# A change to a kernel

A Trainium2 kernel in raw Bass. Each change is traced through the code before it is run; then its result is given, and at the end why.

## The inputs

From the reference program:

~~~python
kernel_name = 'mk_early_fusion_embed_d2_tok_img1024_r4_2883b9'
~~~

The reference program's inputs, by name, type and shape:

~~~text
x: float32 [32, 96, 96, 3]
x_txt: int32 [32, 32]
L0_tok_W_proj: float32 [256, 768]
L0_tok_b_proj: float32 [256]
L0_tok_pos_emb: float32 [36, 256]
L0_txt_weights: float32 [1026, 256]
L0_attn_ln_gamma: float32 [256]
L0_attn_ln_beta: float32 [256]
L0_attn_Wq: float32 [32, 32]
L0_attn_bq: float32 [32]
L0_attn_Wk: float32 [32, 32]
L0_attn_bk: float32 [32]
L0_attn_Wv: float32 [32, 32]
L0_attn_bv: float32 [32]
L0_attn_Wp: float32 [32, 32]
L0_attn_u_bias: float32 [8, 32]
L0_attn_v_bias: float32 [8, 32]
L0_attn_Wo: float32 [256, 256]
L0_attn_bo: float32 [256]
L0_ffn_w1: float32 [1024, 256]
L0_ffn_conv_w: float32 [1024, 1, 3]
L0_ffn_conv_b: float32 [1024]
L0_ffn_w2: float32 [256, 1024]
L1_attn_qkv_w: float32 [48, 256]
L1_attn_qkv_b: float32 [48]
L1_attn_proj_w: float32 [256, 256]
L1_attn_proj_b: float32 [256]
L1_ffn_Wr: float32 [8, 256]
L1_ffn_br: float32 [8]
L1_ffn_W1: float32 [8, 1024, 256]
L1_ffn_b1: float32 [8, 1024]
L1_ffn_W2: float32 [8, 256, 1024]
L1_ffn_b2: float32 [8, 256]
~~~

## The kernel

This version passes the check below. Parts that the changes do not touch are left out, as marked.

~~~python
import numpy as np
import concourse.bass as bass
from concourse import mybir
from contextlib import ExitStack
F32 = mybir.dt.float32
BF16 = mybir.dt.bfloat16
I32 = mybir.dt.int32
U32 = mybir.dt.uint32
ALU = mybir.AluOpType
ACT = mybir.ActivationFunctionType
AX = mybir.AxisListType
RED = bass.bass_isa.ReduceOp
P = 128
B, S_IMG, S_TXT = 32, 36, 32
S = S_IMG + S_TXT
NTOK = B * S
D = 256
C = D // P
TILES = NTOK // P
PAIRS = TILES // 2
LN_STEPS = PAIRS + 1
HALF = 6
HALVES = ((0, 2 * HALF), (2 * HALF, TILES))
PARTS = (HALVES, tuple((t, min(t + 2, TILES)) for t in range(0, TILES, 2)), HALVES, HALVES)
# ... lines 25 to 27 left out
EGN = B // EG * S_IMG
NTXT = B * S_TXT
TAB = S_TXT + 2
H, DH = 8, 32
HC = H // C
DEEP = 4
SCORE_LAG = 4
LAG = 6
# ... lines 36 to 38 left out
FJ = FF // P
GB = 4
GN = GB * S
GROUPS = B // GB
# ... lines 43 to 45 left out
MAX_TILES = (NTOK + E * (P - 1)) // P
ON_POOL = 8
EPS = 1e-5
MAGIC = 1.5 * 2.0 ** 23
PSUM_W = 512
WE = C * FF + FJ * D
# ... lines 52 to 63 stand in the diff
def wait(e, sem, v):
    if isinstance(v, int) and v <= 0:
        return
    e.wait_ge(sem, v)
def program(nc, a, out):
    ctx = ExitStack()
    with ctx:
# ... lines 71 to 99 left out
        ident = sb("ident", [P, P])
        identb = sb("identb", [P, P], BF16)
        onesf = sb("onesf", [P, P])
# ... lines 103 to 120 left out
        convw = sb("convw", [P, FJ * 3])
# ... lines 122 to 174 left out
        x1 = [r.take([2 * D]) for _ in range(2)]
# ... lines 176 to 179 left out
        qdiag = [*(r.take([P]) for _ in range(TILES - 1)), last_tile[1]]
# ... lines 181 to 201 left out
        diag = r.take([len(PE_CHUNKS), 3, P])
        fo = [r.take([C, GN]) for _ in range(2)]
        ziT = yT_t[:, 0:NTOK].bitcast(BF16).rearrange("p (c n) -> p c n", c=C)
        rsb = yT_t[:, NTOK:2 * NTOK]
# ... lines 206 to 247 left out
        zeros = Region(moe_w, RAW_SLOT * WE, (RAW_SLOT + 1) * WE).take([MAX_TILES // 3 * D])
# ... lines 249 to 259 left out
        ps = ctx.enter_context(nc.psum_tensor("ps", [P, 8, PSUM_W], F32))
# ... lines 261 to 263 left out
        (pool_past, sync_past, ld_emb, ld_txt, ld_ln, ld_at, ld_w12, ld_ff, ld_a1, ld_pj, ld_rt, ld_b2, ld_pe,
         ld_moe, ld_moe5, ld_moe467,
         consts, iotas, txt_step, posb_ok, emb_mm, emb_out, txt_mm, txt_out,
         ln_tokps, ln_tok, ln_bn, ln_ba, ln_mv, ln_ve, ln_rstd, ln_z, ln_zT, ln_out,
         q_z, q_amax, q_step, q_inv, q_scaled, q_mul, q_diag, q_bps,
         wq_abs, wq_sum, wq_mean, wq_inv, wq_a, wq_b, wq_done, pj_done) = [sem(n) for n in (
             "pool_past sync_past ld_emb ld_txt ld_ln ld_at ld_w12 ld_ff ld_a1 ld_pj ld_rt ld_b2 ld_pe "
             "ld_moe ld_moe5 ld_moe467 "
             "consts iotas txt_step posb_ok emb_mm emb_out txt_mm txt_out "
             "ln_tokps ln_tok ln_bn ln_ba ln_mv ln_ve ln_rstd ln_z ln_zT ln_out "
             "q_z q_amax q_step q_inv q_scaled q_mul q_diag q_bps "
             "wq_abs wq_sum wq_mean wq_inv wq_a wq_b wq_done pj_done").split()]
        (at_bias, at_pbps, at_pbd, at_wvops, at_wvo, at_turn, at_free, at_vps, at_v, at_posps, at_posp, at_cps, at_s,
         at_mx, at_sub, at_p, at_pTps, at_pT, at_ctxps, at_rz, at_ctx, at_res, at_ones) = [
             sem(n) for n in (
                 "at_bias at_pbps at_pbd at_wvops at_wvo at_turn at_free at_vps at_v at_posps at_posp at_cps at_s "
                 "at_mx at_sub at_p at_pTps at_pT at_ctxps at_rz at_ctx at_res at_ones").split()]
        (ff_pad, ff_diag, ff_cv, ff_mm, ff_u, ff_t1, ff_t2, ff_s, ff_av, ff_mx, ff_tps, ff_scale, ff_dgs, ff_ips, ff_sps, ff_mr, ff_mul, ff_si, ff_ops, ff_fo, ff_res) = [sem(n) for n in (
             "ff_pad ff_diag ff_cv ff_mm ff_u ff_t1 ff_t2 ff_s ff_av ff_mx ff_tps ff_scale "
# ... lines 283 to 286 left out
        (z_kept, rt_c, rt_lgps, rt_lg, rt_step, rt_cntps, rt_pos, rt_te, rt_pps, rt_cb, sc_zero, sc_rows,
         mo_b1, mo_xTps, mo_xT, mo_hps, mo_ha, mo_hb, mo_yps, mo_y,
         fin_add, fin_pool, fin_pool_out, fin_out, st_zero) = [
            sem(n) for n in (
                "z_kept rt_c rt_lgps rt_lg rt_step rt_cntps rt_pos rt_te rt_pps rt_cb sc_zero sc_rows "
                "mo_b1 mo_xTps mo_xT mo_hps mo_ha mo_hb mo_yps mo_y "
                "fin_add fin_pool fin_pool_out fin_out st_zero").split()]
# ... lines 294 to 299 left out
        fin_in = [sem(f"fin_in{i}") for i in range(GATH)]
        block = ctx.enter_context(nc.Block())
        def tokps(par):
            return ps[:, par, :]
        def zTps(par):
# ... lines 305 to 316 stand in the diff
            return g * len(DVE_CHUNKS) + sum(c <= j for c in DVE_CHUNKS)
        def batches(part, order):
            for s in range(-1, B + LAG + 1):
                for name, lag in order:
                    if name in ("first", "second", "quant", "features"):
                        part[name](s)
                    elif 0 <= s - lag < B:
                        part[name](s - lag)
        def first_of(s):
# ... lines 326 to 332 left out
            if r == 3 and g - 2 in range(PAIRS - 1):
                return [("ln", g - 2, 0)]
# ... lines 335 to 345 left out
        steps = B + LAG + 1
        for s in range(-1, steps):
            for use in (*first_of(s), *((("ctxT", s - LAG),) if 0 <= s - LAG < B else ()), *second_of(s)):
                turns[use] = len(turns)
        for u in range(PAIRS - 1, LN_STEPS):
            turns["ln", u, 0] = len(turns)
        @block.sync
        def _(sp):
# ... lines 354 to 366 left out
            for t, n in ((convw, "conv_w"), (convb, "conv_b")):
                sp.dma_start(t[:, :], a[n]).then_inc(ld_ff, 16)
# ... lines 369 to 386 left out
            batches({"back": scores_back, "out": scores_out}, [("out", 0), ("back", 1)])
            sp.wait_ge(st_zero, 1)
            for n in range(3):
                k = MAX_TILES // 3 * P
                for rows in (xs, ys):
                    sp.dma_start(rows[n * k:(n + 1) * k, :].rearrange("(p t) d -> p (t d)", p=P),
                                 zeros).then_inc(sc_zero, 16)
# ... lines 394 to 428 left out
            for lo in range(ON_POOL, TILES, 3):
                hi = min(lo + 3, TILES)
                sp.wait_ge(fin_add, hi - ON_POOL)
                sp.dma_start(out[lo * P:hi * P, :].rearrange("(t p) d -> p t d", p=P), tm[:, lo:hi]
# ... lines 433 to 437 left out
        def _(gp):
            gp.iota(gidx, [[1, NTXT]], base=0, channel_multiplier=0,
                    allow_small_or_imprecise_dtypes=True).then_inc(iotas, 1)
            gp.iota(base.rearrange("p (b s) -> p b s", b=B), [[S_TXT, B], [0, S_TXT]], base=0,
# ... lines 442 to 444 left out
            gp.memset(ident[:, :], 0.0).then_inc(consts, 1)
            gp.memset(onesf[:, :], 1.0).then_inc(consts, 1)
# ... lines 447 to 450 left out
            gp.affine_select(out=ident[:, :], in_=ident[:, :], compare_op=ALU.not_equal, fill=1.0,
# ... lines 452 to 459 left out
            gp.tensor_copy(identb[:, :], ident[:, :]).then_inc(consts, 1)
            def past(gp):
                gp.sem_inc(pool_past, 1)
            def ln_rstd_part(k, part):
                lo, hi = PARTS[k][part]
                n = part_of(k, part) + 1
                gp.wait_ge(ln_mv, n)
                if k == 0:
                    gp.tensor_scalar(ve[:, lo:hi], var[:, lo:hi], 1.0 + EPS, EPS * EPS,
                                     ALU.mult, ALU.add).then_inc(ln_ve, 1)
                else:
                    gp.tensor_scalar(ve[:, lo:hi], var[:, lo:hi], EPS, None, ALU.add).then_inc(ln_ve, 1)
                gp.wait_ge(ln_ve, n)
                gp.tensor_tensor(rstd[:, lo:hi], ve[:, lo:hi], neg_half[:, lo:hi], ALU.pow).then_inc(ln_rstd, 1)
            def ln_rstd_all(k):
                for part in range(len(PARTS[k])):
                    ln_rstd_part(k, part)
            def step_diagonal(u):
                gp.wait_ge(q_step, u + 1)
                for t in range(2 * u, 2 * u + pairs(u)):
                    ins = gp.tensor_tensor(qdiag[t], ident[:, :], qstep[:, t:t + 1].to_broadcast([P, P]), ALU.mult)
                ins.then_inc(q_diag, 1)
# ... lines 482 to 487 stand in the diff
                        gp.wait_ge(wq_abs, n + 1)
                        gp.partition_all_reduce(wsum[:, 2 + n:3 + n], w1m[:, n:n + 1], P,
                                                RED.add).then_inc(wq_sum, 1)
            def subtract_max(b):
                gp.wait_ge(at_mx, b + 1)
                gp.tensor_tensor(sx[b % 2], sx[b % 2], mx[b % 2].unsqueeze(2).to_broadcast([S, H, S]),
                                 ALU.subtract).then_inc(at_sub, 1)
            def quant_scales(s):
                u, r = (s - LAG - 5) // GB, (s - LAG - 5) % GB
                if u in range(PAIRS - 1):
                    if r == 1:
# ... lines 499 to 522 stand in the diff
                gp.tensor_tensor(dgs, ident[0:S, 0:S].unsqueeze(1).to_broadcast([S, GB, S]),
                                 tk_out.unsqueeze(2).to_broadcast([S, GB, S]), ALU.mult).then_inc(ff_dgs, 1)
            def ff_add(g):
                gp.wait_ge(ff_fo, 2 * g + 2)
                at = slice(g * GN, (g + 1) * GN)
                gp.tensor_tensor(hT[:, :, at], hT[:, :, at], fo[g % 2], ALU.add).then_inc(ff_res, 1)
# ... lines 529 to 535 left out
            gp.wait_ge(rt_lg, LN_STEPS)
# ... lines 537 to 547 left out
            gp.wait_ge(z_kept, LN_STEPS)
# ... lines 549 to 573 left out
        def _(act):
# ... lines 575 to 578 left out
            for m in range(4):
                c, half = m // 2, m % 2
                act.wait_ge(txt_mm, m + 1)
                dst = hT[:, c].rearrange("p (b s) -> p b s", s=S)[:, half * B // 2:(half + 1) * B // 2, S_IMG:S]
                act.activation(dst, ps[:, 4 + m, 0:PSUM_W].rearrange("p (b s) -> p b s", s=S_TXT),
                               ACT.Copy).then_inc(txt_out, 1)
            for c in range(C):
                act.wait_ge(at_pbps, c + 1)
                act.activation(pbd[:, c], ps[:, 4 + c, 0:HC * SP1], ACT.Copy).then_inc(at_pbd, 1)
            def evac_tok(k):
                def step(u, par, n):
                    g = through(k, u)
                    act.wait_ge(ln_tokps, g + 1)
                    act.activation(tm_t[:, u * 2 * D:(u * 2 + n) * D], tokps(par)[:, 0:n * D],
                                   ACT.Copy).then_inc(ln_tok, 1)
                for u in range(LN_STEPS):
                    step(u, u % 2, pairs(u))
            def evac_zT(k):
                def step(u, par, n):
                    g = k * LN_STEPS + u
                    act.wait_ge(ln_zT, g + 1)
                    w = n * P
                    if k == 0:
                        for c in range(C):
                            ins = act.activation(yT[:, c, u * 2 * P:u * 2 * P + w], zTps(par)[:, c * w:(c + 1) * w],
                                                 ACT.Identity, bias=beta[:, c:c + 1], scale=gamma[:, c:c + 1])
                    elif k == 2:
                        src = zTps(par)[:, 0:C * w].rearrange("p (c n) -> p c n", c=C)
                        ins = act.activation(yT[:, :, u * 2 * P:u * 2 * P + w], src, ACT.Copy)
                    else:
                        wait(act, rt_lgps, u - 1)
                        src = zTps(par)[:, 0:C * w].rearrange("p (c n) -> p c n", c=C)
                        ins = act.activation(zTs[par][:, :, 0:w], src, ACT.Copy)
                    ins.then_inc(ln_out, 1)
                    if k == 3:
                        act.activation(hT_t[:, u * 2 * D:(u * 2 + n) * D], z[par][:, 0:n * D],
                                       ACT.Copy).then_inc(z_kept, 1)
                for u in range(LN_STEPS):
                    step(u, u % 2, pairs(u))
# ... lines 618 to 620 left out
            for k in range(C):
                act.wait_ge(at_wvops, k + 1)
                act.activation(wvo[:, k], ps[:, 4 + k, 0:D], ACT.Copy).then_inc(at_wvo, 1)
# ... lines 624 to 628 left out
            def evac_v(b):
                act.wait_ge(at_vps, b + 1)
                wait(act, at_ctxps, b - 1)
                act.activation(vaug[b % 2][:, :, 0:DH], ps[0:S, 1, 0:D].rearrange("p (h d) -> p h d", h=H),
                               ACT.Copy).then_inc(at_v, 1)
            def evac_ctxT(b):
                act.wait_ge(at_turn, turns["ctxT", b] + 1)
                act.activation(ctxT[b // GB % 2][:, :, b % GB * S:(b % GB + 1) * S],
                               ps[:, 0, 0:C * S].rearrange("p (c n) -> p c n", c=C), ACT.Copy).then_inc(at_free, 1)
            def evac_pT(b):
                act.wait_ge(at_pTps, b + 1)
                wait(act, at_ctxps, b)
                act.activation(prT.rearrange("p (a h) c -> p a (h c)", a=C), ps[0:S, 6:8, 0:HC * S],
                               ACT.Copy).then_inc(at_pT, 1)
            def evac_pos(b):
                act.wait_ge(at_posps, b + 1)
                wait(act, at_out[b % SHIFTS], 16 * (b // SHIFTS))
                act.activation(posp[b % SHIFTS], ps[0:S, 2:4, 0:HC * SP1], ACT.Copy).then_inc(at_posp, 1)
# ... lines 647 to 653 left out
                        act.activation(qv[g % 2][:, c], ps[:, 0, 0:GN], ACT.Identity, bias=bqv[:, c:c + 1])
                        act.activation(qu[g % 3][:, c], ps[:, 0, 0:GN], ACT.Identity,
                                       bias=bqu[:, c:c + 1]).then_inc(at_free, 1)
            def evac_ln(uses):
                for use in uses:
                    if use[0] == "ln":
# ... lines 660 to 675 stand in the diff
                    evac_features(u)
            act.wait_ge(at_bias, 1)
            batches({"features": features, "exp": exps, "v": evac_v, "ctxT": evac_ctxT, "pT": evac_pT, "pos": evac_pos,
                     "first": lambda s: (evac_q(first_of(s)), evac_ln(first_of(s))),
# ... lines 680 to 688 stand in the diff
                act.activation(tt[j], uu[j // 2][:, j % 2, :, 1:S + 1], ACT.Identity, bias=convb[:, j:j + 1],
                               scale=convw[:, 3 * j + 1:3 * j + 2]).then_inc(ff_t1, 1)
            def silu(g, j):
                if j == 0:
                    wait(act, ff_si, g - 1)
                dst = sv[g % 2]
                if j in PE_CHUNKS:
                    act.wait_ge(ff_cv, on_pe(g, j))
                    src = ps[:, CONV_BANKS[(on_pe(g, j) - 1) % 2], 0:GN]
                    act.activation(dst[:, j], src, ACT.Silu, bias=convb[:, j:j + 1]).then_inc(ff_s, 1)
# ... lines 699 to 704 left out
                wait(act, ff_mx, 4 * g + 1 if k > 1 else 4 * g - 2 + k)
                act.activation(av[k % 2], sv[g % 2][:, 2 * k:2 * k + 2], ACT.Abs).then_inc(ff_av, 1)
            def out_scale(g):
                act.wait_ge(ff_sps, g + 1)
                wait(act, ff_fo, 2 * g)
                act.activation(mrs, ps[:, SCALE_BANK, 0:GN], ACT.Copy).then_inc(ff_mr, 1)
# ... lines 711 to 724 stand in the diff
                n = 2 if u < PAIRS else 1
                act.activation(tm_t[:, u * 2 * D:(u * 2 + n) * D], tokps(u % 2)[:, 0:n * D],
                               ACT.Copy).then_inc(ln_tok, 1)
            for u in range(5):
                tok_step(u)
            out_scale(GROUPS - 1)
            for u in range(5, LN_STEPS):
# ... lines 732 to 740 left out
            def evac_o7(g, par):
                act.wait_ge(a1_ops, g + 1)
                act.activation(o7[par], ps[0:HS, 4, 0:GN], ACT.Copy).then_inc(a1_o, 1)
# ... lines 744 to 757 left out
            def evac_x(i):
                act.wait_ge(mo_xTps, i + 1)
                wait(act, mo_hps, i - 1)
                act.activation(xT[i % 2], ps[:, 6 + i % 2, 0:D], ACT.Copy).then_inc(mo_xT, 1)
# ... lines 762 to 775 left out
        def _(dve):
# ... lines 777 to 786 left out
            step(dve.scalar_tensor_tensor(sepv, tokf, 4.0, gidx, ALU.is_equal, ALU.mult))
# ... lines 788 to 790 left out
            step(dve.scalar_tensor_tensor(padv, tokf, 1.0, padv, ALU.is_equal, ALU.mult))
# ... lines 792 to 798 left out
            step(dve.scalar_tensor_tensor(runs, runs, 1.0, runp, ALU.add, ALU.mult))
# ... lines 800 to 806 left out
            for g in range(EG):
                for c in range(C):
                    m = g * C + c
                    dve.wait_ge(emb_mm, m + 1)
                    nb = B // EG
# ... lines 812 to 815 left out
            def ternary_part(b):
# ... lines 817 to 823 left out
                elif b == 2:
                    dve.wait_ge(wq_sum, 2)
                    dve.tensor_scalar(w1m[:, :], wsum[:, 2:4], 1.0 / (D * FF), EPS, ALU.mult,
# ... lines 827 to 829 left out
                elif b == 3:
                    dve.wait_ge(wq_inv, 1)
                    for n, raw in enumerate((w1raw, w2raw)):
                        dve.tensor_scalar(raw, raw, wsum[:, n:n + 1], MAGIC, ALU.mult, ALU.add).then_inc(wq_a, 1)
# ... lines 834 to 836 left out
                elif b in (6, 7):
                    dve.wait_ge(wq_b, n + 1)
                    dve.tensor_scalar(wi_n, raw, 1.0, None, ALU.min).then_inc(wq_done, 1)
# ... lines 840 to 844 left out
            def moments(k, part):
                lo, hi = PARTS[k][part]
                b, m = bnv[:, lo:hi], bsum[:, :, lo:hi]
                n = 2 * part_of(k, part)
                dve.wait_ge(ln_bn, k * LN_STEPS + (hi + 1) // 2)
                dve.tensor_tensor(m[:, 0], b[:, :, 2], b[:, :, 5], ALU.add)
                dve.tensor_tensor(m[:, 1], b[:, :, 1], b[:, :, 4], ALU.subtract)
                dve.tensor_tensor(m[:, 2], b[:, :, 1], b[:, :, 4], ALU.add).then_inc(ln_ba, 1)
                dve.wait_ge(ln_ba, n + 1)
                dve.scalar_tensor_tensor(m[:, 3], m[:, 1], 0.25, m[:, 1], ALU.mult, ALU.mult)
                dve.tensor_scalar(mean[:, lo:hi], m[:, 2], 0.5, None, ALU.mult).then_inc(ln_ba, 1)
                dve.wait_ge(ln_ba, n + 2)
                dve.scalar_tensor_tensor(var[:, lo:hi], m[:, 0], 1.0 / D, m[:, 3], ALU.mult,
                                         ALU.add).then_inc(ln_mv, 1)
            def gather_stats(k):
                for u in range(HALF):
                    stats(k, u, u % 2, 2)
                moments(k, 0)
                for u in range(HALF, LN_STEPS):
                    stats(k, u, u % 2, pairs(u))
                moments(k, 1)
            def normalise(k):
                def step(u, par, n):
                    g = k * LN_STEPS + u
# ... lines 869 to 871 left out
                    for m in range(n):
                        t = 2 * u + m
                        ins = dve.tensor_scalar(z[par][:, m * D:(m + 1) * D], tm[:, t], mean[:, t:t + 1],
                                                rstd[:, t:t + 1], ALU.subtract, ALU.mult)
                    ins.then_inc(ln_z, 1)
                for u in range(LN_STEPS):
# ... lines 878 to 881 left out
                    step(u, u % 2, pairs(u))
# ... lines 883 to 891 left out
            def norm_ctx(b):
# ... lines 893 to 898 left out
                dve.tensor_tensor(ctxn, c_ps[:, :, 0:DH], rz.unsqueeze(2).to_broadcast([S, H, DH]),
                                  ALU.mult).then_inc(at_ctx, 1)
# ... lines 901 to 909 left out
            def evac_ko(uses):
                for use in uses:
                    what, g, c = use
                    if what in ("q", "ln"):
# ... lines 914 to 919 left out
                    else:
                        wait(dve, at_cps, GB * (g - 1))
                        for h in range(HC):
                            ins = dve.tensor_scalar(
                                kbd[g % 2][:, c].rearrange("p b (h n) -> p b h n", h=HC)[:, :, h],
                                ps[:, 0, 0:GN].rearrange("p (b n) -> p b n", b=GB), bk0[:, 0:1], hmask[:, h:h + 1],
                                ALU.add, ALU.mult)
                        ins.then_inc(at_free, 1)
            def quant_stats(u):
                dve.wait_ge(at_free, turns["ln", u, 0] + 1)
                for m in range(pairs(u)):
                    t = 2 * u + m
                    ins = dve.bn_stats(bn[:, t * 6:(t + 1) * 6], x1[u % 2][:, m * D:(m + 1) * D])
                ins.then_inc(ln_bn, 1)
            def quant_largest(u):
                n = pairs(u)
                dve.wait_ge(ln_rstd, part_of(1, u) + 1)
                for m in range(n):
                    t = 2 * u + m
                    x = x1[u % 2][:, m * D:(m + 1) * D]
                    ins = dve.tensor_scalar(x, x, mean[:, t:t + 1], rstd[:, t:t + 1], ALU.subtract, ALU.mult)
                ins.then_inc(q_z, 1)
                dve.wait_ge(q_z, u + 1)
                dve.tensor_reduce(amax[:, 2 * u:2 * u + n],
                                  x1[u % 2][:, 0:n * D].rearrange("p (t d) -> p t d", t=n), AX.X, ALU.max,
                                  apply_absolute_value=True).then_inc(q_amax, 1)
            def quant_round(u):
                n = pairs(u)
                at = slice(2 * u, 2 * u + n)
                dve.wait_ge(q_amax, u + 1)
                dve.tensor_scalar(qstep[:, at], amax[:, at], EPS, 1.0 / 127.0, ALU.max, ALU.mult).then_inc(q_step, 1)
                dve.wait_ge(q_step, u + 1)
                dve.reciprocal(qinv[:, at], qstep[:, at]).then_inc(q_inv, 1)
                dve.wait_ge(q_inv, u + 1)
                for m in range(n):
                    t = 2 * u + m
                    x = x1[u % 2][:, m * D:(m + 1) * D]
                    dve.tensor_scalar(x, x, qinv[:, t:t + 1], MAGIC, ALU.mult, ALU.add).then_inc(q_scaled, 1)
                dve.wait_ge(q_scaled, 2 * u + n)
                for m in range(n):
                    ins = dve.tensor_scalar(zq[2 * u + m], x1[u % 2][:, m * D:(m + 1) * D], -MAGIC, None, ALU.add)
                ins.then_inc(q_mul, 1)
            def quant(s):
                u, r = (s - LAG - 5) // GB, (s - LAG - 5) % GB
                if u in range(PAIRS - 1):
                    if r == 0:
                        quant_stats(u)
                    elif r == 1:
                        moments(1, u)
                    elif r == 2:
                        quant_largest(u)
                    else:
                        quant_round(u)
            dve.wait_ge(consts, 10)
            batches({"norm": norm_ctx, "add": add_scores, "max": row_max, "ternary": ternary_part, "quant": quant,
# ... lines 975 to 986 stand in the diff
                dve.wait_ge(ln_out, LN_STEPS + min(g + 2, LN_STEPS))
                if g > 0:
                    wait(dve, ff_cv, on_pe(g - 1, 2 * p + 1))
                    wait(dve, ff_t2, 2 * on_dve(g - 1, 2 * p + 1))
                b = UP_BANKS[n % 2]
                dve.tensor_tensor(uu[p][:, :, :, 1:S + 1],
                                  ps[:, b:b + 2, 0:GN].rearrange("p j (b s) -> p j b s", b=GB),
                                  rsb[:, g * GN:(g + 1) * GN].rearrange("p (b s) -> p b s", b=GB)
                                  .unsqueeze(1).to_broadcast([P, 2, GB, S]), ALU.mult).then_inc(ff_u, 1)
            def taps(g, j):
# ... lines 997 to 999 left out
                dve.scalar_tensor_tensor(tt[j], u[:, :, 0:S], convw[:, 3 * j:3 * j + 1], tt[j],
                                         ALU.mult, ALU.add).then_inc(ff_t2, 1)
                dve.wait_ge(ff_t2, 2 * n - 1)
                dve.scalar_tensor_tensor(tt[j], u[:, :, 2:S + 2], convw[:, 3 * j + 2:3 * j + 3], tt[j],
                                         ALU.mult, ALU.add).then_inc(ff_t2, 1)
# ... lines 1005 to 1012 left out
            def token_scales(g):
                dve.wait_ge(ff_tps, g + 1)
                dve.tensor_reduce(tk_max, ps[0:S, SCALE_BANK, 0:GB * P].rearrange("p (b k) -> p b k", b=GB),
                                  AX.X, ALU.max).then_inc(ff_scale, 1)
                dve.wait_ge(ff_scale, 5 * g + 1)
                dve.tensor_scalar(tk_s, tk_max, EPS, 1.0 / 127.0, ALU.max, ALU.mult).then_inc(ff_scale, 1)
# ... lines 1019 to 1021 left out
                dve.tensor_scalar(tk_out, tk_s, w1m[0:S, 1:2], None, ALU.mult).then_inc(ff_scale, 1)
                dve.wait_ge(ff_scale, 5 * g + 3)
                wait(dve, ff_ips, g)
                dve.tensor_tensor(dgi, ident[0:S, 0:S].unsqueeze(1).to_broadcast([S, GB, S]),
                                  tk_inv.unsqueeze(2).to_broadcast([S, GB, S]), ALU.mult).then_inc(ff_scale, 1)
            def scale_up(g, half):
                dve.wait_ge(ff_ips, g + 1)
                x = sv[g % 2][:, half * JP:(half + 1) * JP]
                dve.tensor_tensor(x, x, ps[:, SCALE_BANK, 0:GN].unsqueeze(1).to_broadcast([P, JP, GN]),
                                  ALU.mult).then_inc(ff_mul, 1)
# ... lines 1032 to 1035 left out
            def ff_out_half(g, c):
                dve.wait_ge(ff_ops, 2 * g + c + 1)
                dve.wait_ge(ff_mr, g + 1)
                wait(dve, ff_res, g - 1)
                dve.tensor_tensor(fo[g % 2][:, c], ps[:, DOWN_BANK, 0:GN], mrs, ALU.mult).then_inc(ff_fo, 1)
            def pair_stats(*us):
                for u in us:
                    stats(2, u, u % 2, pairs(u))
            dve.wait_ge(ff_pad, JP)
# ... lines 1045 to 1050 stand in the diff
                taps(g, 1)
# ... lines 1052 to 1061 stand in the diff
                if g > 0:
# ... lines 1063 to 1068 stand in the diff
                    round_si(g - 1)
            larger(GROUPS - 1, 3)
            largest(GROUPS - 1)
            token_scales(GROUPS - 1)
            ff_out_half(GROUPS - 2, 0)
            ff_out_half(GROUPS - 2, 1)
# ... lines 1075 to 1081 left out
            moments(2, 0)
            pair_stats(6, 7, 8)
            moments(2, 1)
# ... lines 1085 to 1092 left out
            def mask7(g, par):
                dve.wait_ge(a1_wps, g + 1)
                dve.tensor_tensor(w7[par], ps[0:S, 3, 0:GN].rearrange("p (b n) -> p b n", b=GB),
                                  cmask[:, :].unsqueeze(1).to_broadcast([S, GB, S]), ALU.mult).then_inc(a1_w, 1)
# ... lines 1097 to 1111 left out
            dve.wait_ge(ln_out, 3 * LN_STEPS)
# ... lines 1113 to 1127 left out
            dve.wait_ge(rt_lgps, LN_STEPS)
            dve.tensor_tensor(lgv, ps[:, 4, 0:TILES * E].rearrange("p (t e) -> p t e", e=E),
                              br[:, :].unsqueeze(1).to_broadcast([P, TILES, E]), ALU.add).then_inc(rt_lg, LN_STEPS)
# ... lines 1131 to 1136 left out
            dve.wait_ge(rt_lg, LN_STEPS)
            rstep(dve.tensor_reduce(rcol, lgv, AX.X, ALU.max))
            rstep(dve.tensor_tensor(rt, lgv, rcol.unsqueeze(2).to_broadcast([P, TILES, E]), ALU.is_equal))
            rstep(dve.tensor_tensor(rt, rt, rev.unsqueeze(1).to_broadcast([P, TILES, E]), ALU.mult))
# ... lines 1141 to 1150 left out
            rstep(dve.tensor_tensor_scan(tend, onesf[:, 0:E], nt, 0.0, ALU.mult, ALU.add))
            rstep(dve.tensor_tensor(tst, tend, nt, ALU.subtract))
            rstep(dve.tensor_scalar(tst, tst, float(P), None, ALU.mult))
# ... lines 1154 to 1156 left out
            rstep(dve.tensor_tensor(rt, rt, oh, ALU.mult))
# ... lines 1158 to 1161 left out
            for par in range(2):
                rstep(dve.tensor_scalar(cntp[0:1, par:par + 1], tend[0:1, E - 1:E], 0.5, (0.25, -0.25)[par],
                                        ALU.mult, ALU.add))
            rstep(dve.tensor_scalar(cntp[0:1, 0:2], cntp[0:1, 0:2], MAGIC, -MAGIC, ALU.add, ALU.add))
            dve.tensor_scalar(used[:, :], cntp[0:1, 0:2], 16.0, None, ALU.mult)
# ... lines 1167 to 1200 left out
        def _(pe):
# ... lines 1202 to 1220 left out
            def to_tokens(k, *us):
                for u in us:
# ... lines 1223 to 1227 left out
                    for m in range(pairs(u)):
                        t = 2 * u + m
                        for c in range(C):
                            ins = pe.transpose(tokps(u % 2)[:, m * D + c * P:m * D + (c + 1) * P],
                                               hT[:, c, t * P:(t + 1) * P], ident[:, :])
                    ins.then_inc(ln_tokps, 1)
            def to_features(k):
                for u in range(LN_STEPS):
                    par, n, g = u % 2, pairs(u), k * LN_STEPS + u
                    pe.wait_ge(ln_z, (k - 1 if k > 1 else k) * LN_STEPS + u + 1)
                    wait(pe, ln_out, g - 1)
                    for c in range(C):
                        for m in range(n):
                            lo = c * n * P + m * P
                            ins = pe.transpose(zTps(par)[:, lo:lo + P], z[par][:, m * D + c * P:m * D + (c + 1) * P],
                                               ident[:, :])
# ... lines 1244 to 1246 left out
            to_tokens(0, *range(LN_STEPS))
            pe.wait_ge(ld_at, 160)
            pe.wait_ge(at_pbd, 2)
# ... lines 1250 to 1266 left out
            def values(b):
                wait(pe, at_ctx, b)
                for c in range(C):
                    ins = pe.transpose(ps[0:S, 1, c * P:(c + 1) * P], yT[:, c, b * S:(b + 1) * S], ident[:, :])
                ins.then_inc(at_vps, 1)
            def transpose_ctx(b):
# ... lines 1273 to 1275 left out
                for c in range(C):
                    ins = pe.transpose(ps[:, 0, c * S:(c + 1) * S], flat[:, c * P:(c + 1) * P], ident[0:S, 0:S])
                ins.then_inc(at_turn, 1)
            def transpose_p(b):
                pe.wait_ge(at_p, b + 1)
                wait(pe, at_pT, b)
                for h in range(H):
                    ins = pe.transpose(ps[0:S, 6 + h // HC, h % HC * S:(h % HC + 1) * S], pr[b % 2][:, h],
                                       ident[0:S, 0:S])
# ... lines 1285 to 1293 left out
            def context(b):
                pe.wait_ge(at_pT, b + 1)
# ... lines 1296 to 1300 left out
            def project(uses):
                for use in uses:
                    what, g, c = use
                    wait(pe, at_free, turns[use])
                    if what == "ln":
# ... lines 1306 to 1312 stand in the diff
                            ins = pe.matmul(ps[:, 0, 0:GN], wvo[:, k, c * P:(c + 1) * P], ctxT[g % 2][:, k],
                                            start=(k == 0), stop=(k == C - 1))
                    else:
                        w = wq_bd if what == "q" else wk_bd
                        ins = pe.matmul(ps[:, 0, 0:GN], w[:, :], yT[:, c, g * GN:(g + 1) * GN],
                                        start=True, stop=True)
                    ins.then_inc(at_turn, 1)
# ... lines 1320 to 1335 stand in the diff
                if features_at(s):
                    pe.wait_ge(at_s, B)
                    pe.wait_ge(at_posp, B)
                for u in features_at(s):
                    quant_features(u)
            pe.wait_ge(ln_out, LN_STEPS)
            pe.wait_ge(at_bias, 1)
            pe.wait_ge(at_wvo, C)
            pe.wait_ge(at_ones, 2)
            batches({"content": content, "v": values, "ctxT": transpose_ctx, "pT": transpose_p, "pos": position,
                     "context": context, "first": lambda s: project(first_of(s)),
# ... lines 1347 to 1359 stand in the diff
                    for c in range(C):
                        ins = pe.matmul(ps[:, UP_BANKS[n % 2] + m, 0:GN], w1v[:, c, j * P:(j + 1) * P],
                                        ziT[:, c, g * GN:(g + 1) * GN], start=(c == 0), stop=(c == C - 1))
                ins.then_inc(ff_mm, 1)
            def convolve(g, j):
                n = on_pe(g, j) - 1
                pe.wait_ge(ff_u, JP * g + j // 2 + 1)
                if n > 1:
                    before = PE_CHUNKS[(n - 2) % len(PE_CHUNKS)]
                    wait(pe, ff_s, (n - 2) // len(PE_CHUNKS) * FJ + before + 1)
                for k in range(3):
                    ins = pe.matmul(ps[:, CONV_BANKS[n % 2], 0:GN], diag[:, PE_CHUNKS.index(j), k],
                                    uu[j // 2][:, j % 2, :, k:k + S], start=(k == 0), stop=(k == 2))
                ins.then_inc(ff_cv, 1)
            def largest_T(g):
                pe.wait_ge(ff_mx, 4 * g + 4)
                wait(pe, ff_mr, g)
                for b in range(GB):
                    ins = pe.transpose(ps[0:S, SCALE_BANK, b * P:(b + 1) * P], am[g % 2][:, b * S:(b + 1) * S],
                                       ident[:, :])
                ins.then_inc(ff_tps, 1)
            def spread_inverse(g):
                pe.wait_ge(ff_scale, 5 * g + 5)
                pe.matmul(ps[:, SCALE_BANK, 0:GN], onesf[0:S, :], dgi.rearrange("p b s -> p (b s)"),
                          start=True, stop=True).then_inc(ff_ips, 1)
            def spread_scale(g):
                pe.wait_ge(ff_mul, 2 * g + 2)
                pe.wait_ge(ff_dgs, g + 1)
                pe.matmul(ps[:, SCALE_BANK, 0:GN], onesf[0:S, :], dgs.rearrange("p b s -> p (b s)"),
                          start=True, stop=True).then_inc(ff_sps, 1)
            def down(g, c):
                pe.wait_ge(ff_si, g + 1)
                wait(pe, ff_fo, 2 * g + c)
                for j in range(FJ):
# ... lines 1394 to 1406 stand in the diff
                        largest_T(g - 1)
                    if p == 2 and g > 0:
                        spread_inverse(g - 1)
                    for j in (2 * p, 2 * p + 1):
                        if j in PE_CHUNKS:
# ... lines 1412 to 1489 left out
            to_tokens(3, *range(LN_STEPS))
            def z_transposed(u, par, n):
                g = 3 * LN_STEPS + u
                pe.wait_ge(ln_z, 2 * LN_STEPS + u + 1)
                wait(pe, ln_out, g - 1)
                for c in range(C):
                    for m in range(n):
                        lo = c * n * P + m * P
                        ins = pe.transpose(zTps(par)[:, lo:lo + P], z[par][:, m * D + c * P:m * D + (c + 1) * P],
                                           ident[:, :])
                ins.then_inc(ln_zT, 1)
            def router(u, par, n):
                pe.wait_ge(ln_out, 3 * LN_STEPS + u + 1)
# ... lines 1503 to 1509 left out
            for u in range(1, LN_STEPS):
                z_transposed(u, u % 2, pairs(u))
                router(u - 1, (u - 1) % 2, 2)
            router(PAIRS, 0, 1)
# ... lines 1514 to 1522 left out
            def rows_T(i):
                pe.wait_ge(mo_xin[i % 2], 16 * (i // 2) + 16)
                wait(pe, mo_xT, i - 1)
                for c in range(C):
                    ins = pe.transpose(ps[:, 6 + i % 2, c * P:(c + 1) * P], xt[i % 2][:, c * P:(c + 1) * P],
                                       ident[:, :])
# ... lines 1529 to 1562 left out
def lay_out(i):
# ... lines 1564 to 1567 left out
    def heads(w):
        m = np.zeros((P, P), w.dtype)
# ... lines 1570 to 1576 left out
    pe = np.zeros((S, D), np.float32)
    pe[:, 0::2] = np.sin(pos * div)
    pe[:, 1::2] = np.cos(pos * div)
    pe_bd = np.zeros((P, C, HC, SP1), np.float32)
    for c in range(C):
        for h in range(HC):
            lo = (c * HC + h) * DH
            pe_bd[h * DH:(h + 1) * DH, c, h, 1:] = pe[:, lo:lo + DH].T
    hp = 6
    patches = (i["x"].reshape(B, hp, 16, hp, 16, 3).transpose(0, 1, 3, 2, 4, 5)
# ... lines 1587 to 1623 left out
def kernel(**inputs):
# ... lines 1625 to 1636 left out
    return r.results[0]["out_rows"].reshape(B, S, D)
~~~

## The check

Each version is built for the chip and then run in the instruction-level simulator with its race detector on. The run must end, and the outputs must be finite and agree with the reference within bounds. A version can fail by a data race, a semaphore race, a deadlock, NaN or inf, wrong values, a read of memory that it has not written, or a refusal by the build. The simulator fills memory that was never written with NaN and refuses most reads of bytes that still belong to an earlier tile. The race detector takes semaphore waits and drains, with what follows from them, as order. Queue order serves between TensorE's matmuls and transposes, except in the row-tile case below; on another engine it does not order a compute instruction's write after an earlier compute instruction's read, whatever the distance. It also counts as data races, when nothing orders them, two engines on one PSUM bank and 32-partition quadrant, reads included; two matmuls from different row tiles of one tiling mode into one bank and quadrant; and two Pool instructions in which different Q7 cores both read or both write the same 16 partitions, the cores being counted from each operand's start partition. A wait on an engine's compute instruction covers its earlier compute instructions. Most reads of SBUF or PSUM bytes last written under another tensor's name are refused, padding included.

## Change 1, to the kernel above

~~~diff
--- before.py
+++ after.py
@@ -52,12 +52,13 @@
 W_EARLY = 3
 HEAD_SLOT = 3
 W1_BUFS = 3
+LATE = 6
 DIAG_SLOT, RAW_SLOT = 4, 5
 JP = FJ // 2
 NPAIR = GROUPS * JP
 PE_CHUNKS = (0, 2, 4, 5, 6, 7)
 DVE_CHUNKS = (1, 3)
-UP_BANKS = (0, 6)
+UP_BANKS = (6, 0)
 CONV_BANKS = (2, 3)
 SCALE_BANK = 4
 DOWN_BANK = 5
@@ -305,12 +306,18 @@
             return ps[:, 2 + par, :]
         def pairs(u):
             return 2 if u < PAIRS else 1
+        def rows_bank(u):
+            return 0 if u < PAIRS - 1 else DOWN_BANK
+        def features_ps(u):
+            return zTps(u % 2) if u < LATE else ps[:, SCALE_BANK, 0:D]
+        def scales_ps(u):
+            return ps[:, 4 + u % 2, 0:2 * P] if u < LATE else ps[:, SCALE_BANK, D:D + 2 * P]
         def part_of(k, part):
             return sum(len(PARTS[i]) for i in range(k)) + part
         def through(k, u):
             return (k - (k > 1)) * LN_STEPS + u
         def features_at(s):
-            return {B + LAG - 2: (0, 1), B + LAG - 1: (2, 3), B + LAG: (4,)}.get(s, ())
+            return {B + LAG - 2: (0, 1), B + LAG - 1: (2, 3), B + LAG: (4, 5)}.get(s, ())
         def on_pe(g, j):
             return g * len(PE_CHUNKS) + sum(c <= j for c in PE_CHUNKS)
         def on_dve(g, j):
@@ -482,6 +489,15 @@
             ln_rstd_all(0)
             for par in range(2):
                 gp.memset(vaug[par][:, :, DH:DH + 1], 1.0).then_inc(at_ones, 1)
+            def tap_diagonals(b):
+                if b == 0:
+                    gp.wait_ge(ld_ff, 32)
+                    gp.wait_ge(at_pbd, 2)
+                if b < 3 * len(PE_CHUNKS):
+                    n, k = b // 3, b % 3
+                    j = PE_CHUNKS[n]
+                    gp.tensor_scalar(diag[:, n, k], ident[:, :], convw[:, 3 * j + k:3 * j + k + 1], None,
+                                     ALU.mult).then_inc(ff_diag, 1)
             def weight_sums(b):
                 if b == 2:
                     for n in range(2):
@@ -499,24 +515,17 @@
                         ln_rstd_part(1, u)
                     if r == 3:
                         step_diagonal(u)
-            batches({"sub": subtract_max, "weights": weight_sums, "quant": quant_scales},
-                    [("sub", SCORE_LAG), ("weights", 0), ("quant", 0)])
-            gp.wait_ge(wq_done, 2)
-            gp.memset(zeros, 0.0).then_inc(st_zero, 1)
-            gp.wait_ge(ld_ff, 32)
-            gp.wait_ge(at_pbd, 2)
-            for n, j in enumerate(PE_CHUNKS):
-                for k in range(3):
-                    ins = gp.tensor_scalar(diag[:, n, k], ident[:, :], convw[:, 3 * j + k:3 * j + k + 1], None,
-                                           ALU.mult)
-            ins.then_inc(ff_diag, 1)
-            for u in (PAIRS - 1, PAIRS):
-                ln_rstd_part(1, u)
-                step_diagonal(u)
+            batches({"sub": subtract_max, "weights": weight_sums, "quant": quant_scales, "taps": tap_diagonals},
+                    [("sub", SCORE_LAG), ("weights", 0), ("quant", 0), ("taps", 0)])
             gp.wait_ge(at_cps, B)
             for u in uu:
                 gp.memset(u[:, :, :, 0:1], 0.0)
                 gp.memset(u[:, :, :, S + 1:S + 2], 0.0).then_inc(ff_pad, 1)
+            for u in (PAIRS - 1, PAIRS):
+                ln_rstd_part(1, u)
+                step_diagonal(u)
+            gp.wait_ge(wq_done, 2)
+            gp.memset(zeros, 0.0).then_inc(st_zero, 1)
             def scale_diagonal(g):
                 gp.wait_ge(ff_scale, 5 * g + 4)
                 wait(gp, ff_sps, g)
@@ -660,16 +669,18 @@
                         u = use[1]
                         act.wait_ge(at_turn, turns[use] + 1)
                         wait(act, q_mul, u - 1)
-                        act.activation(x1[u % 2][:, 0:pairs(u) * D], ps[:, 0, 0:pairs(u) * D],
+                        act.activation(x1[u % 2][:, 0:pairs(u) * D], ps[:, rows_bank(u), 0:pairs(u) * D],
                                        ACT.Copy).then_inc(at_free, 1)
             def evac_features(u):
                 n = pairs(u) * P
                 act.wait_ge(ln_zT, LN_STEPS + u + 1)
                 act.wait_ge(at_vps, B)
-                src = zTps(u % 2).bitcast(BF16)[:, 0:C * n].rearrange("p (c n) -> p c n", c=C)
+                if u >= LATE:
+                    act.wait_ge(q_bps, u + 1)
+                src = features_ps(u).bitcast(BF16)[:, 0:C * n].rearrange("p (c n) -> p c n", c=C)
                 act.activation(ziT[:, :, u * 2 * P:u * 2 * P + n], src, ACT.Copy)
                 act.wait_ge(q_bps, u + 1)
-                act.activation(rsb[:, u * 2 * P:u * 2 * P + n], ps[:, 4 + u % 2, 0:n], ACT.Copy,
+                act.activation(rsb[:, u * 2 * P:u * 2 * P + n], scales_ps(u)[:, 0:n], ACT.Copy,
                                scale=w1m[:, 0:1]).then_inc(ln_out, 1)
             def features(s):
                 for u in features_at(s):
@@ -680,9 +691,6 @@
                      "second": lambda s: evac_q(second_of(s))},
                     [("exp", LAG - 1), ("first", 0), ("pT", LAG - 1), ("v", LAG - 1), ("pos", 0), ("ctxT", LAG),
                      ("second", 0), ("features", 0)])
-            evac_ln([("ln", PAIRS - 1, 0), ("ln", PAIRS, 0)])
-            for u in range(5, LN_STEPS):
-                evac_features(u)
             def tap_mid(g, j):
                 act.wait_ge(ff_u, JP * g + j // 2 + 1)
                 wait(act, ff_s, (g - 1) * FJ + j + 1)
@@ -711,14 +719,24 @@
             act.wait_ge(ld_ff, 32)
             for g in range(GROUPS):
                 tap_mid(g, 1)
+                if g == 0:
+                    evac_ln([("ln", PAIRS - 1, 0)])
                 silu(g, 0)
                 if g > 1:
                     out_scale(g - 2)
+                if g == 1:
+                    evac_features(PAIRS)
                 tap_mid(g, 3)
                 for j in range(1, FJ):
                     silu(g, j)
                     if j % 2 == 1:
                         magnitude(g, j // 2)
+                    if g == 0 and j == 1:
+                        evac_ln([("ln", PAIRS, 0)])
+                    if g == 0 and j == 5:
+                        evac_features(PAIRS - 2)
+                if g == 0:
+                    evac_features(PAIRS - 1)
             out_scale(GROUPS - 2)
             def tok_step(u):
                 act.wait_ge(ln_tokps, through(2, u) + 1)
@@ -975,12 +993,6 @@
                      "first": lambda s: evac_ko(first_of(s)), "second": lambda s: evac_ko(second_of(s))},
                     [("norm", LAG), ("add", SCORE_LAG), ("first", 0), ("max", SCORE_LAG), ("ternary", 0), ("second", 0),
                      ("quant", 0)])
-            for u in (PAIRS - 1, PAIRS):
-                quant_stats(u)
-                moments(1, u)
-            for u in (PAIRS - 1, PAIRS):
-                quant_largest(u)
-                quant_round(u)
             def dequant(n):
                 g, p = n // JP, n % JP
                 dve.wait_ge(ff_mm, n + 1)
@@ -1045,6 +1057,9 @@
             dequant(0)
             for g in range(GROUPS):
                 dequant(JP * g + 1)
+                if g == 0:
+                    quant_stats(PAIRS - 1)
+                    moments(1, PAIRS - 1)
                 if g > 0:
                     larger(g - 1, 3)
                     largest(g - 1)
@@ -1052,10 +1067,17 @@
                 dequant(JP * g + 2)
                 if g > 0:
                     token_scales(g - 1)
+                else:
+                    quant_stats(PAIRS)
+                    moments(1, PAIRS)
                 taps(g, 3)
+                if g == 0:
+                    quant_largest(PAIRS - 1)
                 if g > 1:
                     ff_out_half(g - 2, 0)
                 dequant(JP * g + 3)
+                if g == 0:
+                    quant_round(PAIRS - 1)
                 larger(g, 1)
                 if g > 1:
                     ff_out_half(g - 2, 1)
@@ -1063,6 +1085,9 @@
                     scale_up(g - 1, 0)
                 if g + 1 < GROUPS:
                     dequant(JP * g + 4)
+                if g == 0:
+                    quant_largest(PAIRS)
+                    quant_round(PAIRS)
                 larger(g, 2)
                 if g > 0:
                     scale_up(g - 1, 1)
@@ -1306,7 +1331,7 @@
                         for m in range(pairs(g)):
                             t = 2 * g + m
                             for k in range(C):
-                                ins = pe.transpose(ps[:, 0, m * D + k * P:m * D + (k + 1) * P],
+                                ins = pe.transpose(ps[:, rows_bank(g), m * D + k * P:m * D + (k + 1) * P],
                                                    hT[:, k, t * P:(t + 1) * P], ident[:, :])
                     elif what == "out":
                         for k in range(C):
@@ -1320,16 +1345,16 @@
             def quant_features(u):
                 n = pairs(u)
                 pe.wait_ge(q_mul, u + 1)
-                wait(pe, ln_out, LN_STEPS + u - 1)
+                wait(pe, ln_out, LN_STEPS + (u if u > LATE else u - 1))
                 for c in range(C):
                     for m in range(n):
                         lo = c * n * P + m * P
-                        ins = pe.transpose(zTps(u % 2).bitcast(BF16)[:, lo:lo + P],
+                        ins = pe.transpose(features_ps(u).bitcast(BF16)[:, lo:lo + P],
                                            zq[2 * u + m][:, c * P:(c + 1) * P], identb[:, :])
                 ins.then_inc(ln_zT, 1)
                 pe.wait_ge(q_diag, u + 1)
                 for m in range(n):
-                    ins = pe.matmul(ps[:, 4 + u % 2, m * P:(m + 1) * P], onesf[:, :], qdiag[2 * u + m],
+                    ins = pe.matmul(scales_ps(u)[:, m * P:(m + 1) * P], onesf[:, :], qdiag[2 * u + m],
                                     start=True, stop=True)
                 ins.then_inc(q_bps, 1)
             def features(s):
@@ -1347,13 +1372,12 @@
                      "second": lambda s: project(second_of(s)), "features": features},
                     [("content", SCORE_LAG), ("first", 0), ("pT", LAG - 1), ("v", LAG - 1), ("pos", 0), ("ctxT", LAG),
                      ("context", LAG - 1), ("second", 0), ("features", 0)])
-            project([("ln", PAIRS - 1, 0), ("ln", PAIRS, 0)])
-            for u in range(5, LN_STEPS):
-                quant_features(u)
             w1v = w1i.rearrange("p (c f) -> p c f", c=C)
             w2v = w2i.rearrange("p (j d) -> p j d", j=FJ)
             def up(n):
                 g, p = n // JP, n % JP
+                if p == 0:
+                    pe.wait_ge(ln_out, LN_STEPS + min(g + 2, LN_STEPS))
                 wait(pe, ff_u, n - 1)
                 for m in range(2):
                     j = 2 * p + m
@@ -1394,13 +1418,23 @@
                     ins = pe.matmul(ps[:, DOWN_BANK, 0:GN], w2v[:, j, c * P:(c + 1) * P], si[:, j],
                                     start=(j == 0), stop=(j == FJ - 1))
                 ins.then_inc(ff_ops, 1)
-            pe.wait_ge(ln_out, 2 * LN_STEPS)
             pe.wait_ge(wq_done, 2)
-            pe.wait_ge(ff_diag, 1)
+            pe.wait_ge(ff_diag, 3 * len(PE_CHUNKS))
+            pe.wait_ge(at_pT, B)
             up(0)
+            pe.wait_ge(ln_out, LN_STEPS + LATE)
+            project([("ln", PAIRS - 1, 0)])
             up(1)
             for g in range(GROUPS):
                 for p in range(JP):
+                    if g == 0 and p == 1:
+                        project([("ln", PAIRS, 0)])
+                    if g == 0 and p == 3:
+                        quant_features(PAIRS - 2)
+                    if g == 1 and p == 0:
+                        quant_features(PAIRS - 1)
+                    if g == 1 and p == 1:
+                        quant_features(PAIRS)
                     if p == 0 and g > 1:
                         spread_scale(g - 2)
                     if p == 1 and g > 0:
~~~

### Trace

1. The diff, in order.
- Constants: `LATE = 6` is new, and `UP_BANKS` becomes (6, 0).
- Helpers: `rows_bank` sends row transposes u=7, 8 to bank 5. `features_ps` and `scales_ps` send u≥6 to bank 4, features in columns 0:256 and scales in 256:512. `features_at` adds u=5.
- Pool: `tap_diagonals` moves into the batches, one `ff_diag` per tap. The pad memsets, late `ln_rstd_part`/`step_diagonal` and `st_zero` are reordered.
- ACT: `evac_ln` and `evac_features` take the new banks. Late calls move from before the feed-forward into its g=0 and g=1.
- DVE: late quantisation of u=7, 8 moves into g=0.
- PE: `project` and `quant_features` take the new banks. `up` gains a `ln_out` wait at p==0. Late `project`/`quant_features` calls move in among `up(0)`, `up(1)` and the (g, p) loop, and the preamble waits change.

2. Numbers. TILES is 17, PAIRS 8, LN_STEPS 9, GN 272, JP 4, and u=8 has one tile. In the batches s ends at 38, where (38-11) gives u=6, r=3, so quantisation of u=0..6 stays there. Features 0..5 are in the batches; 6, 7, 8 are late.

3. Does `up` see finished `ziT` columns? Group g ends at token (g+1)*272-1. For g=0 that is 271, in pair 1; for g=6 it is 1903, in pair 7; for g=7 it is 2175, in pair 8. The required counts are 2, 8 and 9, which `LN_STEPS + min(g + 2, LN_STEPS)` gives. DVE's `dequant` has the same wait for `rsb`. Closed by that line.

4. `ff_diag`. Pool's `tap_diagonals` runs b=0..31 and acts for b<18: n=b//3, k=b%3, 18 increments. PE waits for `3 * len(PE_CHUNKS)` = 18. The count agrees. What `diag`'s region held before is in left-out allocation lines; the waits on `ld_ff` and `at_pbd` were kept.

5. First banks in the new preamble. `up(0)` writes banks 6 and 7. Their last printed reader is `evac_pT`, which reads `ps[0:S, 6:8, ...]`, and `pe.wait_ge(at_pT, B)` covers all 32. Next, `pe.wait_ge(ln_out, LN_STEPS + LATE)` is 15, so ACT has finished features 0..5, the read of `scales_ps(5)` in bank 5 included. `project` of u=7 into bank 5 follows it, and its `wait(pe, at_free, turns[use])` covers the last bank 0 reader before `up(1)` writes banks 0 and 1. Bank 1's `evac_v` lies earlier on ACT than the evacuations counted by 15.

6. Bank 5 between u=7 and u=8. `project` of u=8 waits `at_free` ≥ turns["ln",8,0], one above u=7's turn, which only ACT's evacuation of u=7 supplies. `x1[1]` for u=7 is guarded by `wait(act, q_mul, u - 1)` = 6, which covers u=5; u=8 waits 7, covering u=6. Both hold.

7. Can the new interleaving deadlock in g=0? ACT: `tap_mid(0,1)` needs `ff_u` 1 from `dequant(0)`; `evac_ln` of u=7 needs only PE's earlier `project`. DVE: `dequant(1)`, then `quant_stats(7)`, which needs that evacuation; `moments(1,7)` feeds Pool, whose pad memsets are already done. PE at p=1 projects u=8 after ACT's evacuation of u=7. ACT's `evac_ln` of u=8 follows `silu(0,1)`, needing `taps(0,1)`, which precedes `quant_stats(8)` on DVE. No cycle appears there.

8. Does it hold later? `evac_features(6)` on ACT follows `magnitude(0,2)`, which needs `ff_mx` 1 from `larger(0,1)`. PE reaches `quant_features(6)` at p=3, needing `q_mul` 7 and `ln_out` 14, both available. `quant_features(7)` at g=1, p=0 needs `q_mul` 8 and `ln_out` 9+7=16, given by `evac_features(6)`. `quant_features(8)` at g=1, p=1 needs `q_mul` 9 and `ln_out` 17. ACT's `evac_features(8)` follows `silu(1,0)`, whose convolve(1,0) is at p=0. The placement of the later `up` calls is left out; the printed waits show no cycle.

9. Within bank 4, u=6: PE writes features, then scales; ACT must not read features while the matmul writes scales in the same bank. `if u >= LATE: act.wait_ge(q_bps, u + 1)` comes before the first read. Between u=6 and 7, and 7 and 8, `wait(pe, ln_out, LN_STEPS + (u if u > LATE else u - 1))` asks for the previous evacuation. For u=6 the value 14 covers `evac_features(4)`, the prior bank 4 reader. These close.

10. Who uses bank 4 after u=8? `SCALE_BANK` is 4, and PE's next instructions at g=1, p=1 are: `quant_features(PAIRS)`, then `if p == 1 and g > 0:` `largest_T(g - 1)`, that is `largest_T(0)`. It transposes into `ps[0:S, SCALE_BANK, b*P:(b+1)*P]`, b=0..3: all 512 columns of partitions 0..67. ACT's `evac_features(8)` reads the same bank over 128 partitions, features first, then scales. Question: what makes `largest_T(0)` wait for that read?

11. Its waits are `pe.wait_ge(ff_mx, 4 * g + 4)` = 4 and `wait(pe, ff_mr, g)`, which for 0 issues nothing. `ff_mx` 4 comes from DVE's `largest(0)`, issued in g=1 after `dequant(5)` and `larger(0, 3)`. Could that imply `evac_features(8)`? DVE's `dequant` in g=1 needs only `ln_out` 9+3=12, not 18. The bodies of `larger` and `largest` are left out, but their input for group 0 is `magnitude(0,3)`, which on ACT precedes even `evac_features(7)`. The ACT read of u=8 comes later, after `tap_mid(1,1)` and `silu(1,0)`.

12. Concrete order: `evac_features(7)` lifts `ln_out` to 17; DVE has passed `quant_round(8)` and may already have raised `ff_mx` to 4. PE issues the two bf16 transposes and the matmul of u=8, then finds `ff_mx` met and starts `largest_T(0)` at once. ACT waits on `q_bps` 9, raised by that matmul, so its read begins just as PE overwrites the bank. The guard of step 9 sits in `quant_features` alone, and no u=9 exists to apply it. The first printed PE wait for `ln_out` 18 is `up` of g=7, far later.

13. Consequence. A PE write and an ACT read on one bank and quadrant overlap; the Trainium skill's PSUM page says the hardware does not arbitrate such pairs but raises a collision, and that readers mostly get wrong data. The detector counts both the overwrite and the bank conflict. DVE's `token_scales(0)` read of bank 4, after `ff_tps` 1, is likewise unordered with the ACT read.

14. Remaining places. `st_zero` now follows `step_diagonal(8)` on Pool; its consumer is sync's DMAs, whose later uses are left out. Bank 5's next user `down` follows bank 5's last evacuation, which `quant_features(8)` already implies through `q_mul` 9.

15. Weighing. The waits are live and counts agree, so a hang is unlikely. The unordered pair `evac_features(8)` and `largest_T(0)` on bank 4 exists on every schedule as a missing edge. Wrong values could follow but the detector meets the race first. The forecast is a data race.

Verdict before the run: it fails with a data race (chance of passing: 5 in 100).

### Result

The version failed with a data race.

~~~text
PsumBankConflict: PSUM bank conflict (core 0): PE WRITE(ps) and the earlier Activation READ(ps) both use PSUM bank 4, partitions 0-31, and nothing orders them: the earlier instruction is Activation instruction #274 and engine PE is only synchronized with Activation instructions through #270.
Prior Instruction I-1851 : ACT Activation wait:S[q_bps]>=9 out=[dt.float32@yT_set+4224:[[4352, 128], [1, 128]]] in=[dt.float32@ps_set+2304:[[4096, 128], [1, 128]], 0, dt.float32@w1m_set:[[2, 128], [1, 1]], 0] func=ActivationFunctionType.Copy  update:S[ln_out]++1
Current Instruction I-6750 :  PE Matmult wait:S[ff_mx]>=4 out=[dt.float32@ps_set+2048:[[4096, 68], [1, 128]]] in=[dt.float32@ident_set:[[128, 128], [1, 128]], dt.float32@moe_w_set+31104:[[32768, 128], [1, 68]]] start_tensor_calc=True stop_tensor_calc=True is_transpose=True tile_size=(128, 128) tile_position=(0, 0) 
~~~

## Trying a fix

Steps 10 to 12 found it: PE I-6750, waiting only on `ff_mx` 4, is `largest_T(0)`; I-1851, Activation #274, is the scales read in `evac_features(8)`, while PE knows Activation through #270. A wait for `ln_out` 18 must separate them in bank 4.

~~~diff
--- before.py
+++ after.py
@@ -1436,4 +1436,5 @@
                     if g == 1 and p == 1:
                         quant_features(PAIRS)
+                        pe.wait_ge(ln_out, 2 * LN_STEPS)
                     if p == 0 and g > 1:
                         spread_scale(g - 2)
~~~

`ln_out` 18 comes only from the second read of `evac_features(8)`, so both bank 4 reads precede `largest_T(0)`, and DVE's read follows through `ff_tps`. ACT needs `silu(1, 0)` first, whose convolution belongs to p=0, and `q_bps` 9 from the call just before the wait, so no cycle shows. Later increments come from ACT in order. The risk is a hidden fault in left-out allocations, where late quantisation buffers may share bytes with feed-forward ones. Chance of passing: 83 in 100.

The patched version passed the check.

The run confirms that the wait for `ln_out` 18 removes the race and brings no deadlock in the simulator; the patched version was not run on a chip. It cures the fault: the wait stands directly before `largest_T(0)` in the printed code. The whole change stays; what goes is the overlap of ACT's reads in `evac_features(8)` with that write and with PE's work after it. The forecast's place for the convolution at p=0 rests partly on left-out lines, and the feared buffer overlap did not show.

## Why change 1 failed

The deciding rule is the checker's, and the Trainium skill's PSUM page gives it too: two engines may not use one bank and quadrant unordered. The kernel before the change ran every late evacuation before the feed-forward, which PE began only after `pe.wait_ge(ln_out, 2 * LN_STEPS)`; the change removed that wait. On a chip an overlap raises `PSUM_COLLISION` and mostly corrupts the read, by that page; not run.

The trace in hindsight. Steps 10 to 12 decided it and hold. The result settles the doubt of step 11: `ff_mx` 4, whose producers `larger` and `largest` have their bodies left out, does not imply the late evacuation. Step 7 says that `evac_ln` of u=7 "needs only" PE's `project`; it also waits for `q_mul` 6, as step 6 gives, which DVE raises in the batches, so the answer there stands. Step 8 rested in part on left-out `up` placement. Step 13's second pair, `token_scales(0)` against ACT, is ordered in the patched version: `largest_T(0)` follows ACT's read, and DVE waits for `ff_tps` after it.

To carry over. When a change moves work past a blanket wait into a loop that shares a PSUM bank, check the next use of that bank by another engine, a read included, after the last moved item, above all where its own guard is empty on the first trip, as `wait(pe, ff_mr, g)` is for g=0.
